# A change to a kernel

A Trainium2 kernel in Tile for eight cores. Each change is traced through the code before it is run; then its result is given, and at the end why.

## The inputs

From the reference program:

~~~python
kernel_name = 'mk_conv_preact_d2_conv_nhwc96_bfefe8'
~~~

The reference program's inputs, by name, type and shape, before any split over the cores:

~~~text
x: bfloat16 [8, 64, 64, 96]
L0_conv_in_proj_w: bfloat16 [384, 96]
L0_conv_conv_w: bfloat16 [192, 1, 3, 3]
L0_conv_conv_b: bfloat16 [192]
L0_conv_x_proj_w: bfloat16 [4, 38, 192]
L0_conv_dt_proj_w: bfloat16 [4, 192, 6]
L0_conv_dt_proj_b: bfloat16 [4, 192]
L0_conv_A_logs: bfloat16 [768, 16]
L0_conv_Ds: bfloat16 [768]
L0_conv_ln_g: bfloat16 [192]
L0_conv_ln_b: bfloat16 [192]
L0_conv_out_proj_w: bfloat16 [96, 192]
L1_conv_W1: bfloat16 [384, 96]
L1_conv_b1: bfloat16 [384]
L1_conv_W2: bfloat16 [96, 384]
L1_conv_b2: bfloat16 [96]
L1_conv_coef: bfloat16 [384, 3]
~~~

## The kernel

This version passes the check below. Parts that the changes do not touch are left out, as marked.

~~~python
import numpy as np
import ml_dtypes
import concourse.bass as bass
from concourse import mybir
from concourse.libnrt import PhysicalAddress, get_dma_mask_from_physical, logical_to_physical_core_id
BF = mybir.dt.bfloat16
F32 = mybir.dt.float32
A = mybir.AluOpType
AF = mybir.ActivationFunctionType
PSUM = bass.MemoryType.PSUM
def input_shard_spec():
    return {"x": (("core_a", "core_b", "hbm"), None, None, None)}
def _resample():
    n = 128
    r = np.ones(n)
    r[33:96] = 0.0
    up = np.zeros((n, 64))
    for j in range(64):
        z = np.zeros(n)
        z[2 * j] = 1.0
        up[:, j] = np.fft.ifft(np.fft.fft(z) * 2 * r).real
    r[32] = 0.5
    r[96] = 0.5
    dn = np.zeros((64, n))
    for j in range(n):
        z = np.zeros(n)
        z[j] = 1.0
        dn[:, j] = np.fft.ifft(np.fft.fft(z) * r).real[::2]
    return up, dn
def _consts():
    up, dn = _resample()
    c = np.zeros((128, 840), np.float32)
    c[:, 0:128] = np.eye(128)
    c[0:64, 128:256] = up.T
    c[64:128, 128:256] = up.T
    c[:, 256:320] = dn.T
    m = -np.ones((128, 192), np.float32)
    m[np.arange(128), np.arange(128)] += 192
    c[:, 320:512] = m
    c[:, 512:576] = m[:, 128:192]
    m = -np.ones((128, 192), np.float32)
    m[np.arange(64), 128 + np.arange(64)] += 192
    m[64 + np.arange(64), 128 + np.arange(64)] += 192
    c[:, 576:768] = m
    c[:, 768:832] = m[:, 128:192]
    c[np.arange(128), 832 + np.arange(128) % 8] = 1.0
    g = np.zeros((96, 96), np.float32)
    for i in range(96):
        for j in range(96):
            if i // 3 == j // 3:
                g[i, j] = 1.0 / 3.0
    return c.astype(ml_dtypes.bfloat16), g
def kernel(tc, ins, outs):
    nc = tc.nc
    V, S, G, T = nc.vector, nc.scalar, nc.gpsimd, nc.tensor
# ... lines 56 to 60 left out
    bc_d = nc.dram_tensor("bc_scratch", (4, 2, 38, 2048), BF)
    cb_d = nc.dram_tensor("cb_scratch", (4, 2048), BF)
    HL = 2048
    def small(pool, src, shape, name, rearr=None, f32=True, eng=None):
        t = pool.tile(shape, BF, name=name + "_b")
        (eng or nc.sync).dma_start(out=t[:], in_=src)
        if not f32:
            return t
        t2 = pool.tile(shape, F32, name=name)
        G.tensor_copy(t2[:], t[:])
        return t2
    with tc.tile_pool(name="res", bufs=1) as res:
        wcm = tc.tile_pool(name="w", bufs=1)
        wp = wcm.__enter__()
        xv = x.rearrange("b h w c -> (b h w) c")
        pcm = tc.tile_pool(name="pro", bufs=1)
        pp = pcm.__enter__()
        K = res.tile([128, 840], BF, name="K")
        x_sb = pp.tile([128, 32, 96], BF, name="x_sb")
        xpix = xv.rearrange("(p j) c -> p j c", p=128)
        win = pp.tile([128, 3, 96], BF, name="win")
        wr = pp.tile([128, 96], BF, name="wr")
        wi = ins["L0_conv_in_proj_w"]
        cw_m = wp.tile([128, 9], BF, name="cw_m")
        cw_r = wp.tile([128, 9], BF, name="cw_r")
# ... lines 86 to 95 left out
        ident = K[:, 0:128]
        UT = K[:, 128:256]
        DT = K[:, 256:320]
        Cm = K[:, 320:576]
        Cr = K[:, 576:832]
        G96 = res.tile([96, 96], F32, name="G96")
        nc.sync.dma_start(out=G96[:], in_=gd[:, :])
        nc.gpsimd.dma_start(out=K[:, 128:840], in_=cd[:, 128:840])
        sel8 = K[:, 832:840]
        ones = res.tile([128, 128], BF, name="ones")
        V.memset(ones[:], 1.0)
        sz_m = res.tile([128, 4096], BF, name="sz_m")
        sz_r = res.tile([128, 4096], BF, name="sz_r")
        Ym = res.tile([128, 4096], BF, name="Ym")
        Yr = res.tile([128, 4096], BF, name="Yr")
        WG = res.tile([128, 4, 96], BF, name="WG")
        G.memset(WG[:], 0.0)
        W1T = res.tile([96, 384], BF, name="W1T")
        W2T = res.tile([128, 3, 96], BF, name="W2T")
        W1n = res.tile([128, 3, 96], BF, name="W1n")
        cb = wp.tile([128, 2], BF, name="cb_b")
        ln = wp.tile([128, 4], BF, name="ln_b")
        dtb_b = wp.tile([128, 6], BF, name="dtb_b")
        Dt_b = wp.tile([128, 6], BF, name="Dt_b")
        Al_b = wp.tile([128, 6, 16], BF, name="Al_b")
# ... lines 121 to 127 left out
        xp = pp.tile([38, 4, 192], BF, name="xp")
        dw = pp.tile([128, 6, 12], BF, name="dw")
        wo = pp.tile([96, 192], BF, name="wo")
        w2 = pp.tile([96, 384], BF, name="w2")
# ... lines 132 to 144 left out
        with nc.allow_non_contiguous_dma(reason="tiny vectors"):
# ... lines 146 to 156 left out
        cbf = wp.tile([128, 2], F32, name="cbf")
        V.tensor_copy(cbf[:], cb[:])
        lnf = res.tile([128, 4], F32, name="lnf")
        V.tensor_copy(lnf[:], ln[:])
        dtb = wp.tile([128, 6], F32, name="dtb")
        V.tensor_copy(dtb[:], dtb_b[:])
        Dtf = wp.tile([128, 6], F32, name="Dtf")
        V.tensor_copy(Dtf[:], Dt_b[:])
        An = wp.tile([128, 96], F32, name="An")
        S.activation(An[:], Al_b[:].rearrange("p t n -> p (t n)"), AF.Exp)
        V.tensor_scalar(An[:], An[:], -1.0, None, A.mult)
        cwf_m = wp.tile([128, 9], F32, name="cwf_m")
        V.tensor_copy(cwf_m[:], cw_m[:])
        cwf_r = wp.tile([128, 9], F32, name="cwf_r")
        V.tensor_copy(cwf_r[:], cw_r[:])
        DD = wp.tile([128, 6, 128], BF, name="DD")
        for t in range(6):
            V.tensor_scalar(DD[:, t, :], ident, Dtf[:, t:t + 1], None, A.mult)
        Un = wp.tile([128, 4096], BF, name="Un")
        Uw = wp.tile([128, 4096], BF, name="Uw")
        Ux = wp.tile([128, 4096], BF, name="Ux")
        XPT_m = wp.tile([128, 4, 38], BF, name="XPT_m")
        XPT_r = wp.tile([128, 4, 38], BF, name="XPT_r")
        G.memset(XPT_r[:], 0.0)
        G.memset(Ux[64:128], 0.0)
        dtT = wp.tile([12, 6, 128], BF, name="dtT")
        Yx = wp.tile([128, 4096], BF, name="Yx")
        with tc.tile_pool(name="psP", bufs=8, space=PSUM) as psP:
            def pst(shape, dt=F32):
                return psP.tile(shape, dt, tag="p", name="pst")
            xT = pp.tile([96, 4096], BF, name="xT")
            xn = pp.tile([96, 66, 66], BF, name="xn")
            G.memset(xn[:], 0.0)
            st = pp.tile([96, 8, 6], F32, name="st")
            for g in range(4):
                pt = pst([96, 8, 128], BF)
                for j in range(8):
                    T.transpose(pt[:, j, :], x_sb[:, g * 8 + j, :], ident)
                S.copy(xT[:].rearrange("c (p j) -> c j p", j=32)[:, g * 8:g * 8 + 8, :], pt[:])
                for m in range(2):
                    V.bn_stats(st[:, 2 * g + m, :], pt[:, 4 * m:4 * m + 4, :].rearrange("c j p -> c (j p)"))
            mv = pp.tile([96, 2], F32, name="mv")
            V.bn_aggr(mv[:], st[:].rearrange("p a b -> p (a b)"))
            eps5 = wp.tile([128, 1], F32, name="eps5")
            V.memset(eps5[:], 1e-5)
            def group_stats(mv, pool, psget, nm):
                e2 = pool.tile([96, 2], F32, name=nm + "e2")
# ... lines 204 to 206 left out
                pg = psget([96, 2])
                T.matmul(pg[:], lhsT=G96[:], rhs=e2[:], start=True, stop=True)
                gm = pool.tile([96, 4], F32, name=nm + "gm")
                V.tensor_copy(gm[:, 0:2], pg[:])
# ... lines 211 to 214 left out
                rs = pool.tile([96, 1], F32, name=nm + "rs")
# ... lines 216 to 219 left out
            wt_nm = pp.tile([128, 9, 96], BF, name="wt_nm")
            wt_nr = pp.tile([128, 9, 96], BF, name="wt_nr")
# ... lines 222 to 224 left out
            wT_m = pp.tile([96, 9, 128], BF, name="wT_m")
            wT_r = pp.tile([96, 9, 128], BF, name="wT_r")
# ... lines 227 to 232 left out
            wzT = pp.tile([96, 256], BF, name="wzT")
# ... lines 234 to 261 left out
            V.tensor_copy(W2T[:], pt[:])
            def nat8(ap, i):
                return ap.rearrange("p (t h w) -> p h w t", t=2, w=32)[:, 8 * i:8 * i + 8]
            xd = pp.tile([76, 2, 4096], BF, name="xd")
            for i in range(8):
# ... lines 267 to 278 left out
                for m in range(2):
                    pc = pst([128, 512])
                    T.matmul(pc[:], lhsT=wzT[:, m * 128:m * 128 + 128], rhs=xn[:, 8 * i + 1:8 * i + 9, 1:65], start=True, stop=True)
                    S.activation((sz_m if m == 0 else sz_r)[:, sl], pc[:], AF.Silu)
                for m in range(2):
                    G.tensor_copy(Uw[:].rearrange("p (a w u h) -> p u h a w", a=2, w=32, u=2)[:, m, 4 * i:4 * i + 4],
                                  Un[:].rearrange("p (u h a w) -> p u h a w", u=2, a=2, w=32)[:, m, 4 * i:4 * i + 4])
                for m in range(2):
                    pc = pst([76, 512])
                    for (W_, U_, pn, fl) in ((XPT_m, Un, 128, True), (XPT_r, Ux, 128, False)):
                        rhs = U_[0:pn, :].rearrange("p (t i) -> p t i", t=2)[:, :, 256 * i:256 * i + 256] if m == 0 else nat8(U_[0:pn, :], i)
                        T.matmul(pc[:], lhsT=W_[0:pn, 2 * m:2 * m + 2, :].rearrange("p a b -> p (a b)"), rhs=rhs, start=fl, stop=not fl)
                    if m == 0:
                        V.tensor_copy(xd[:, 0, :].rearrange("p (t i) -> p t i", t=2)[:, :, 256 * i:256 * i + 256], pc[:].rearrange("p (t i) -> p t i", t=2))
                    else:
                        V.tensor_copy(xd[:, 1, :].rearrange("p (t w h) -> p h t w", t=2, h=32)[:, 4 * i:4 * i + 4], pc[:].rearrange("p (h t w) -> p h t w", t=2, w=64))
                if i in (3, 7):
                    hs = slice((i // 4) * 1024, (i // 4) * 1024 + 1024)
                    nc.sync.dma_start(out=bc_d[0, :, :, hs].rearrange("t r i -> r t i"), in_=xd[0:38, 0, :].rearrange("p (t i) -> p t i", t=2)[:, :, hs])
            nc.sync.dma_start(out=bc_d[2].rearrange("t r i -> r t i"), in_=xd[38:76, 0, :].rearrange("p (t i) -> p t i", t=2))
            for j in range(2):
                nc.sync.dma_start(out=bc_d[1 + 2 * j].rearrange("t r i -> r t i"), in_=xd[38 * j:38 * j + 38, 1, :].rearrange("p (t i) -> p t i", t=2))
        pcm.__exit__(None, None, None)
        HW2 = HL // 2
        def ym_w(t, w0, nw):
            return Ym[:].rearrange("p (u h t w) -> p t w u h", u=2, t=2, w=32)[:, t, w0 // 2:(w0 + nw) // 2]
        chunks = []
        for (t, k) in [(0, 0), (2, 2), (1, 1), (3, 3), (4, 0), (5, 2)]:
            back = k >= 2
            for ci, c in enumerate((1, 0) if back else (0, 1)):
                chunks.append(dict(t=t, k=k, back=back, c=c, ci=ci, mixed=t >= 4, U=Ux if t >= 4 else (Un if k % 2 == 0 else Uw)))
        zc = wp.tile([128, 1], BF, name="zc")
        V.memset(zc[:], 0.0)
        with tc.tile_pool(name="lp", bufs=2) as lp, tc.tile_pool(name="l3", bufs=3) as l3, \
                tc.tile_pool(name="l1", bufs=1) as l1, tc.tile_pool(name="l2", bufs=2) as l2, tc.tile_pool(name="l4", bufs=4) as l4, \
                tc.tile_pool(name="psA", bufs=2, space=PSUM) as psA, tc.tile_pool(name="psY", bufs=1, space=PSUM) as psY:
            def prep_load(q):
                t, k, c = q["t"], q["k"], q["c"]
                q["f"] = f = 1 if q["back"] else 0
                q["cs"] = cs = slice(c * HW2, (c + 1) * HW2)
                nj = 2 if q["mixed"] else 1
                w = 128 // nj
                q["dts"] = d_ = l1.tile([128, 2, HW2], BF, tag="dts", name="dts")
                for j in range(nj):
                    nc.sync.dma_start(out=d_[6 * j:6 * j + 6], in_=bc_d[k + j, :, 0:6, cs].rearrange("t r i -> r t i"))
                if q["ci"] == 0:
                    q["hst"] = lp.tile([128, 16], BF, tag="hst", name="hst")
            def cb_load(q):
                k, cs = q["k"], q["cs"]
                nj = 2 if q["mixed"] else 1
                w = 128 // nj
                q["cbd"] = cbd = lp.tile([128, HW2], BF, tag="cbd", name="cbd")
                for j in range(nj):
                    nc.sync.dma_start(out=cbd[w * j:w * j + w, :], in_=cb_d[k + j:k + j + 1, cs].broadcast_to([w, HW2]))
            def cb_mul(q):
                V.tensor_tensor(q["cbd"][:], q["cbd"][:], q["du"][:, q["f"], :], A.mult)
            def prep(q):
                t, cs, f = q["t"], q["cs"], q["f"]
                kk = 12 if q["mixed"] else 6
                dl = lp.tile([128, 2, HW2], F32, tag="dl", name="dl")
                du = lp.tile([128, 2, HW2], BF, tag="du", name="du")
                d2 = lp.tile([128, HW2], F32, tag="d2", name="d2")
                pd = psY.tile([128, 2, HW2], F32, tag="y", name="pd")
                for p in (f, 1 - f):
                    for i in range(2):
                        sl = slice(i * 512, (i + 1) * 512)
                        T.matmul(pd[:, p, sl], lhsT=dtT[0:kk, t, :], rhs=q["dts"][0:kk, p, sl], start=True, stop=True)
                for p in (f, 1 - f):
                    S.activation(dl[:, p, :], pd[:, p, :], AF.Softplus, bias=dtb[:, t:t + 1])
                Uv = q["U"][:].rearrange("p (t i) -> p t i", t=2)[:, :, cs]
                q.update(dl=dl, du=du, d2=d2, Uv=Uv)
            def prep2(q):
                V.tensor_tensor(q["du"][:], q["dl"][:], q["Uv"], A.mult)
                G.tensor_tensor(q["d2"][:], q["dl"][:, 0, :], q["dl"][:, 1, :], A.add)
            def bcast(dst, q, r, par):
                nj = 2 if q["mixed"] else 1
                w = 128 // nj
                for j in range(nj):
                    if par is None:
                        nc.sync.dma_start(out=dst[w * j:w * j + w], in_=bc_d[q["k"] + j, :, r:r + 1, q["cs"]].rearrange("t r i -> r t i").broadcast_to([w, 2, HW2]))
                    else:
                        nc.sync.dma_start(out=dst[w * j:w * j + w], in_=bc_d[q["k"] + j, par, r:r + 1, q["cs"]].broadcast_to([w, HW2]))
            def ldB(st):
                st["B"] = l3.tile([128, 2, HW2], BF, tag="Bb", name="Bb")
                bcast(st["B"], st["q"], 6 + st["n"], None)
            def ldCf(st):
                st["Cf"] = l3.tile([128, HW2], BF, tag="Cf", name="Cf")
                bcast(st["Cf"], st["q"], 22 + st["n"], st["q"]["f"])
            def ldCs(st):
                st["Cs"] = l3.tile([128, HW2], BF, tag="Cs", name="Cs")
                bcast(st["Cs"], st["q"], 22 + st["n"], 1 - st["q"]["f"])
            def asc(st):
                i = st["q"]["t"] * 16 + st["n"]
                return An[:, i:i + 1]
            def expa(st):
                st["a"] = l3.tile([128, 2, HW2], BF, tag="a", name="a")
                S.activation(st["a"][:], st["q"]["dl"][:], AF.Exp, scale=asc(st))
            def expa2(st):
                st["a2"] = l3.tile([128, HW2], F32, tag="a2", name="a2")
                S.activation(st["a2"][:], st["q"]["d2"][:], AF.Exp, scale=asc(st))
            def mulb(st):
                st["b"] = l3.tile([128, 2, HW2], BF, tag="b", name="b")
                V.tensor_tensor(st["b"][:], st["q"]["du"][:], st["B"][:], A.mult)
            def mule(st):
                f = st["q"]["f"]
                st["e"] = l2.tile([128, HW2], BF, tag="e", name="e")
                G.tensor_tensor(st["e"][:], st["a"][:, 1 - f, :], st["b"][:, f, :], A.mult)
            def mulw(st, eng):
                f = st["q"]["f"]
                st["w"] = l3.tile([128, HW2], BF, tag="w", name="w")
                eng.tensor_tensor(st["w"][:], st["a"][:, f, :], st["Cf"][:], A.mult)
            def pairsum(st):
                s_ = 1 - st["q"]["f"]
                st["S"] = psA.tile([128, HW2], F32, tag="S", name="ps")
                for (src, fl) in ((st["b"][:, s_, :], True), (st["e"][:], False)):
                    for i in range(2):
                        sl = slice(i * 512, (i + 1) * 512)
                        T.matmul(st["S"][:, sl], lhsT=ident, rhs=src[:, sl], start=fl, stop=not fl)
            def carry_in(st):
                q = st["q"]
                st["h"] = l3.tile([128, HW2 + 2], BF, tag="h", name="h")
                c0 = HW2 + 1 if q["back"] else 0
                S.copy(st["h"][:, c0:c0 + 1], zc[:] if q["ci"] == 0 else q["hst"][:, st["n"]:st["n"] + 1])
            def carry_out(st):
                q = st["q"]
                if q["ci"] == 0:
                    c0 = 1 if q["back"] else HW2
                    S.copy(q["hst"][:, st["n"]:st["n"] + 1], st["h"][:, c0:c0 + 1])
            def scan(st):
                q = st["q"]
                init = 0.0 if q["ci"] == 0 else q["hst"][:, st["n"]:st["n"] + 1]
                hm, a2, ps = st["h"][:, 1:HW2 + 1], st["a2"], st["S"]
                if not q["back"]:
                    V.tensor_tensor_scan(hm, a2[:], ps[:], init, A.mult, A.add)
                else:
                    V.tensor_tensor_scan(hm[:, ::-1], a2[:, ::-1], ps[:, ::-1], init, A.mult, A.add)
            def mulz(st):
                hp = st["h"][:, 2:HW2 + 2] if st["q"]["back"] else st["h"][:, 0:HW2]
                st["z"] = l4.tile([128, HW2], BF, tag="z", name="z")
                V.tensor_tensor(st["z"][:], st["w"][:], hp, A.mult)
            def mulv(st):
                st["v"] = l4.tile([128, HW2], BF, tag="v", name="v")
                G.tensor_tensor(st["v"][:], st["h"][:, 1:HW2 + 1], st["Cs"][:], A.mult)
            def ysum(st):
                q = st["q"]
                f, n = q["f"], st["n"]
                if n == 0:
                    q["y"] = psY.tile([128, 2, HW2], F32, tag="y", name="y")
                for (src, p) in ((st["z"], f), (st["v"], 1 - f)):
                    for i in range(2):
                        sl = slice(i * 512, (i + 1) * 512)
                        T.matmul(q["y"][:, p, sl], lhsT=ident, rhs=src[:, sl], start=(n == 0), stop=(n == 15))
            def extras(q):
                t, c, f, cs, y = q["t"], q["c"], q["f"], q["cs"], q["y"]
                w0 = c * 32
                for p in range(2):
                    for i in range(2):
                        sl = slice(i * 512, (i + 1) * 512)
                        gs = slice(c * HW2 + i * 512, c * HW2 + (i + 1) * 512)
                        acc = [(DD[:, t, :], q["Uv"][:, p, sl])]
                        if p == f:
                            acc.append((ident, q["cbd"][:, sl]))
                        if t == 2:
                            acc.append((ident, Ym[:].rearrange("p (t i) -> p t i", t=2)[:, p, gs]))
                        elif t in (1, 3):
                            acc.append((ident, ym_w(p, w0 + 16 * i, 16)))
                        elif t == 5:
                            acc.append((ident, Yx[:].rearrange("p (t i) -> p t i", t=2)[:, p, gs]))
                        for l_, r_ in acc:
                            T.matmul(y[:, p, sl], lhsT=l_, rhs=r_, start=False, stop=False)
            def finish(q):
                t, c, f, cs, y = q["t"], q["c"], q["f"], q["cs"], q["y"]
                w0 = c * 32
                for p in (f, 1 - f):
                    if t in (0, 2):
                        S.copy(Ym[:].rearrange("p (t i) -> p t i", t=2)[:, p, cs], y[:, p, :])
                    elif t in (1, 3):
                        S.copy(ym_w(p, w0, 32), y[:, p, :].rearrange("p (w u h) -> p w u h", u=2, h=32))
                    elif t == 4:
                        S.copy(Yx[:].rearrange("p (t i) -> p t i", t=2)[:, p, cs], y[:, p, :])
                    else:
                        S.copy(Yr[0:64].rearrange("p (t i) -> p t i", t=2)[:, p, cs], y[0:64, p, :])
                        o = Yr[64:128].rearrange("p (u h t w) -> p t w u h", u=2, t=2, w=32)[:, p, w0 // 2:w0 // 2 + 16]
                        i_ = y[64:128, p, :].rearrange("p (w u h) -> p w u h", u=2, h=32)
                        if q is chunks[-1]:
                            V.tensor_copy(o, i_)
                        else:
                            S.copy(o, i_)
            def cb_all():
                BC = l1.tile([128, 2, 4, 256], BF, tag="dts", name="BC")
                for k in range(4):
                    for m in range(2):
                        nc.sync.dma_start(out=BC[:, m, k, :], in_=bc_d[k, k // 2, 6 + 16 * m:22 + 16 * m, :].rearrange("n (b c) -> (n b) c", c=256))
                V.tensor_tensor(BC[:, 0], BC[:, 0], BC[:, 1], A.mult)
                pc = psA.tile([128, HW2], F32, tag="S", name="pc")
                for i in range(2):
                    T.matmul(pc[0:8, i * 512:(i + 1) * 512], lhsT=sel8, rhs=BC[:, 0, 2 * i:2 * i + 2, :].rearrange("p a b -> p (a b)"), start=True, stop=True)
                cbr = BC[0:8, 1]
                S.copy(cbr, pc[0:8, :].rearrange("p (a b) -> p a b", a=4))
                nc.sync.dma_start(out=cb_d[:, :].rearrange("k (b c) -> b k c", c=256), in_=cbr)
            steps = [dict(q=q, n=n, i=i) for i, q in enumerate(chunks) for n in range(16)]
            NS = len(steps)
            def at(fn, i, *a):
                if 0 <= i < NS:
                    fn(steps[i], *a)
            E_ = mybir.EngineType
            with tc.manual_schedule(engines={E_.Activation, E_.DVE, E_.Pool, E_.PE, E_.SP}):
                for q in chunks:
                    q["f"] = 1 if q["back"] else 0
                prep_load(chunks[0])
                prep(chunks[0])
                prep2(chunks[0])
                for s in range(-4, NS + 2):
                    at(ldB, s + 4)
                    at(ldCf, s + 3)
                    at(ldCs, s + 1)
                    at(expa, s + 3)
                    at(expa2, s + 2)
                    at(carry_out, s - 1)
                    at(carry_in, s + 1)
                    at(scan, s)
                    at(mulb, s + 2)
                    at(mulz, s)
                    pw = 0 <= s + 1 < NS and steps[s + 1]["n"] in (5, 9, 13)
                    if not pw:
                        at(mulw, s + 1, V)
                    at(mule, s + 1)
                    if pw:
                        at(mulw, s + 1, G)
                    at(mulv, s - 1)
                    at(pairsum, s + 1)
                    at(ysum, s - 2)
                    if s == 1:
                        chunks[1]["hst"] = chunks[0]["hst"]
                        prep_load(chunks[1])
                    if s == 1:
                        prep(chunks[1])
                    if s == 2:
                        cb_all()
                    if s == 4:
                        prep2(chunks[1])
                        cb_load(chunks[0])
                        cb_load(chunks[1])
                    if s - 2 >= 0 and steps[s - 2]["n"] == 4:
                        i = steps[s - 2]["i"]
                        for m in ((0, 1) if i == 0 else (i + 1,)):
                            if m < len(chunks):
                                cb_mul(chunks[m])
                    if s - 2 >= 0 and steps[s - 2]["n"] == 12:
                        extras(steps[s - 2]["q"])
                    if s - 2 >= 0 and steps[s - 2]["n"] == 8:
                        i = steps[s - 2]["i"] + 2
                        if i < len(chunks):
                            if chunks[i]["ci"] == 1:
                                chunks[i]["hst"] = chunks[i - 1]["hst"]
                            prep_load(chunks[i])
                    if s - 2 >= 0 and steps[s - 2]["n"] == 15:
                        i = steps[s - 2]["i"]
                        finish(chunks[i])
                        if i + 2 < len(chunks):
                            prep(chunks[i + 2])
                            cb_load(chunks[i + 2])
                    if s - 2 >= 0 and steps[s - 2]["n"] == 2:
                        i = steps[s - 2]["i"] + 1
                        if 2 <= i < len(chunks):
                            prep2(chunks[i])
        wcm.__exit__(None, None, None)
        with tc.tile_pool(name="t1", bufs=1) as tp, \
                tc.tile_pool(name="psT", bufs=7, space=PSUM) as psT, tc.tile_pool(name="psG", bufs=1, space=PSUM) as psG:
            def ps(shape):
                return psT.tile(shape, F32, tag="t", name="ps")
            x1 = tp.tile([128, 97, 64], BF, name="x1")
            x_w = tp.tile([64, 64, 96], BF, tag="xF", name="x_w")
            nc.sync.dma_start(out=x_w[:], in_=x.rearrange("b h w c -> (b w) h c"))
            coef_b = tp.tile([128, 3, 3], BF, name="coef_b")
            nc.scalar.dma_start(out=coef_b[:], in_=ins["L1_conv_coef"].rearrange("(j p) k -> p j k", p=128))
            b1_b = tp.tile([128, 3], BF, name="b1_b")
            with nc.allow_non_contiguous_dma(reason="tiny vectors"):
                nc.sync.dma_start(out=b1_b[:], in_=ins["L1_conv_b1"].rearrange("(j p) -> p j", p=128))
            b2bc = tp.tile([97, 96], BF, name="b2bc")
            nc.scalar.dma_start(out=b2bc[96:97], in_=ins["L1_conv_b2"].rearrange("(o c) -> o c", o=1))
            G.memset(x1[64:128], 0.0)
            G.memset(x1[0:64, 96:97, :], 1.0)
            halfc = tp.tile([128, 1], BF, name="halfc")
            G.memset(halfc[:], 0.5)
            epsl = tp.tile([128, 1], F32, name="epsl")
            G.memset(epsl[:], 1e-5 * 192.0 * 192.0)
            coef = tp.tile([128, 3, 3], F32, name="coef")
            G.tensor_copy(coef[:], coef_b[:])
            b1f = tp.tile([128, 3], F32, name="b1f")
            G.tensor_copy(b1f[:], b1_b[:])
            W2a = tp.tile([128, 3, 96], BF, name="W2a")
            W2b = tp.tile([128, 3, 96], BF, name="W2b")
# ... lines 572 to 576 left out
            t3m = tc.tile_pool(name="t3", bufs=3)
            t3 = t3m.__enter__()
            def par(ap, i):
                return ap.rearrange("p (t i) -> p t i", t=2)[:, :, i * 256:(i + 1) * 256]
            def nat(ap):
                return ap.rearrange("p (h w t) -> p t h w", t=2, w=32)
            def thw(ap):
                return ap.rearrange("p (t h w) -> p t h w", t=2, w=32)
            pgr = psG.tile([96, 97], F32, name="pgr")
            def centre(i):
                st = {}
                for m in range(2):
                    yc = ps([128, 512])
                    T.matmul(yc[:], lhsT=Cm[:, 128 * m:128 * m + 128], rhs=par(Ym[:], i), start=True, stop=False)
                    T.matmul(yc[:], lhsT=Cr[:, 128 * m:128 * m + 128], rhs=par(Yr[:], i), start=False, stop=True)
                    sq = t3.tile([128, 512], BF, tag="sq%d" % m, name="sq")
                    S.activation(nat(sq[:]), thw(yc[:]), AF.Square)
                    qt = t3.tile([128, 512], BF, tag="q%d" % m, name="qt")
                    V.tensor_tensor(nat(qt[:]), thw(yc[:]), nat((sz_m if m == 0 else sz_r)[:, i * 512:(i + 1) * 512]), A.mult)
                    st[m] = (sq, qt)
                return st
            def project(i, st):
                for hh in range(2):
# ... lines 600 to 605 left out
                    xr = t3.tile([64, 4, 96], F32, tag="xr", name="xr")
# ... lines 607 to 615 left out
                    sd = t3.tile([64, 4], F32, tag="sd", name="sd")
                    S.activation(sd[:], pp_[:, :, 96], AF.Sqrt, scale=1.0 / 192.0, bias=epsl[0:64, 0:1])
                    rs = t3.tile([64, 4], F32, tag="rs", name="rs")
# ... lines 619 to 621 left out
            def gram(i):
                for h in range(8 * i, 8 * i + 8):
                    T.matmul(pgr[:], lhsT=x1[:, 0:96, h], rhs=x1[:, 0:97, h], start=(h == 0), stop=(h == 63))
# ... lines 625 to 634 left out
            tgm, t2m = tc.tile_pool(name="tg", bufs=1), tc.tile_pool(name="t2", bufs=2)
            tg, t2 = tgm.__enter__(), t2m.__enter__()
            E = tg.tile([64, 128, 96], BF, tag="Eg", name="E")
            upX = tg.tile([97, 128, 128], BF, name="upX")
            G.memset(upX[96:97], 1.0)
            ev = [0]
            def evac(o, i, engs=(0, 1)):
                e = engs[ev[0] % len(engs)]
                ev[0] += 1
                if e == 0:
                    S.copy(o, i)
                elif e == 1:
                    V.tensor_copy(o, i)
                else:
                    G.tensor_copy(o, i)
            for c4 in range(24):
# ... lines 651 to 654 left out
                if c4 == 4:
                    e2 = tp.tile([96, 2], F32, name="e2")
                    dg = tp.tile([96, 96], F32, name="dg")
# ... lines 658 to 662 left out
                    gm2 = tp.tile([96, 4], F32, name="gm2")
# ... lines 664 to 668 left out
                    r2 = tp.tile([96, 1], F32, name="r2")
                    V.reciprocal(r2[:], gm2[:, 3:4])
                    W1p = tp.tile([96, 384], BF, name="W1p")
                    V.tensor_scalar(W1p[:], W1T[:], r2[:, 0:1], None, A.mult)
                    mb = tp.tile([96, 1], BF, name="mb")
                    V.tensor_copy(mb[:], gm2[:, 0:1])
                if c4 == 12:
                    b1p = tp.tile([128, 3], F32, name="b1p")
                    v0 = tp.tile([128, 3], F32, name="v0")
# ... lines 678 to 686 left out
                    GT = tp.tile([97, 96], BF, name="GT")
                    V.tensor_scalar(GT[0:96], pq[:], r2[:, 0:1], None, A.mult)
                    vb = tp.tile([128, 3, 97], BF, name="vb")
# ... lines 690 to 700 left out
            g = tg.tile([128, 96, 128], BF, tag="Eg", name="g")
            def hidden(w4):
                sq = t2.tile([128, 3, 512], BF, tag="sq", name="sq")
                ux = upX[0:96, w4 * 4:w4 * 4 + 4, :].rearrange("p w h -> p (w h)")
                for j in range(3):
                    ph = ps([128, 512])
                    T.matmul(ph[:], lhsT=W1p[:, j * 128:(j + 1) * 128], rhs=ux, start=True, stop=True)
                    if j == 1:
                        hb = t2.tile([128, 512], BF, tag="hb", name="hb")
# ... lines 710 to 714 left out
            def mix(w4, sq):
                pg = ps([128, 4, 96])
                for wj in range(4):
                    for j in range(3):
                        T.matmul(pg[:, wj, :], lhsT=sq[:, j, wj * 128:(wj + 1) * 128], rhs=W2b[:, j, :], start=(j == 0), stop=False)
                    T.matmul(pg[:, wj, :], lhsT=upX[:, w4 * 4 + wj, :], rhs=GT[:], start=False, stop=True)
                evac(g[:, :, w4 * 4:w4 * 4 + 4].rearrange("p c w -> p w c"), pg[:], (1, 1, 0))
# ... lines 722 to 726 left out
            F = tp.tile([128, 96, 64], BF, tag="xF", name="F")
            oT = tp.tile([64, 64, 96], BF, name="oT")
# ... lines 729 to 743 left out
            tem = tc.tile_pool(name="te", bufs=1)
            te = tem.__enter__()
            every = te.tile([64, 8, 6144], BF, name="every")
# ... lines 747 to 764 left out
~~~

## The check

Each version is built for the chip and then run in the instruction-level simulator with its race detector on. The run must end, and the outputs must be finite and agree with the reference within bounds. A version can fail by a data race, a semaphore race, a deadlock, NaN or inf, wrong values, a read of memory that it has not written, or a refusal by the build. The simulator fills memory that was never written with NaN and refuses most reads of bytes that still belong to an earlier tile. Tile gives a tile its slot at its first write; tiles of one tag take their slots in the order in which the code first writes them, while other ready work may be reordered; a deadlock over slots is found when the kernel is built.

## Change 1, to the kernel above

~~~diff
--- before.py
+++ after.py
@@ -43,7 +43,7 @@
     m[64 + np.arange(64), 128 + np.arange(64)] += 192
     c[:, 576:768] = m
     c[:, 768:832] = m[:, 128:192]
-    c[np.arange(128), 832 + np.arange(128) % 8] = 1.0
+    c[np.arange(128), 832 + np.arange(128) // 64 * 4 + np.arange(128) % 4] = 1.0
     g = np.zeros((96, 96), np.float32)
     for i in range(96):
         for j in range(96):
@@ -58,7 +58,8 @@
     gd = nc.inline_tensor(gnp, name="kgroup")
     x = ins["x"]
     out = outs[0]
-    bc_d = nc.dram_tensor("bc_scratch", (4, 2, 38, 2048), BF)
+    bc_d = [[nc.dram_tensor("bc_scratch%d%d" % (k, h), (2, 38, 1024), BF) for h in range(2)] for k in range(4)]
+    dg_d = [nc.dram_tensor("diag_scratch%d" % i, (16, 128, 1024), BF) for i in range(2)]
     cb_d = nc.dram_tensor("cb_scratch", (4, 2048), BF)
     HL = 2048
     def small(pool, src, shape, name, rearr=None, f32=True, eng=None):
@@ -188,6 +189,10 @@
             xn = pp.tile([96, 66, 66], BF, name="xn")
             G.memset(xn[:], 0.0)
             st = pp.tile([96, 8, 6], F32, name="st")
+            zt = pp.tile([128, 1024], BF, name="zt")
+            G.memset(zt[:], 0.0)
+            for i in range(2):
+                nc.sync.dma_start(out=dg_d[i][:, :, :].rearrange("n p f -> p n f"), in_=zt[:].unsqueeze(1).broadcast_to([128, 16, 1024]))
             for g in range(4):
                 pt = pst([96, 8, 128], BF)
                 for j in range(8):
@@ -292,12 +297,17 @@
                         V.tensor_copy(xd[:, 0, :].rearrange("p (t i) -> p t i", t=2)[:, :, 256 * i:256 * i + 256], pc[:].rearrange("p (t i) -> p t i", t=2))
                     else:
                         V.tensor_copy(xd[:, 1, :].rearrange("p (t w h) -> p h t w", t=2, h=32)[:, 4 * i:4 * i + 4], pc[:].rearrange("p (h t w) -> p h t w", t=2, w=64))
-                if i in (3, 7):
-                    hs = slice((i // 4) * 1024, (i // 4) * 1024 + 1024)
-                    nc.sync.dma_start(out=bc_d[0, :, :, hs].rearrange("t r i -> r t i"), in_=xd[0:38, 0, :].rearrange("p (t i) -> p t i", t=2)[:, :, hs])
-            nc.sync.dma_start(out=bc_d[2].rearrange("t r i -> r t i"), in_=xd[38:76, 0, :].rearrange("p (t i) -> p t i", t=2))
-            for j in range(2):
-                nc.sync.dma_start(out=bc_d[1 + 2 * j].rearrange("t r i -> r t i"), in_=xd[38 * j:38 * j + 38, 1, :].rearrange("p (t i) -> p t i", t=2))
+                def put(eng, k, h):
+                    hs = slice(h * 1024, h * 1024 + 1024)
+                    eng.dma_start(out=bc_d[k][h][:, :, :].rearrange("t r i -> r t i"), in_=xd[38 * (k // 2):38 * (k // 2) + 38, k % 2, :].rearrange("p (t i) -> p t i", t=2)[:, :, hs])
+                if i == 3:
+                    put(nc.sync, 0, 0)
+                    put(nc.sync, 2, 0)
+            put(nc.gpsimd, 0, 1)
+            put(nc.gpsimd, 2, 1)
+            for k in (1, 3):
+                for h in range(2):
+                    put(nc.gpsimd, k, h)
         pcm.__exit__(None, None, None)
         HW2 = HL // 2
         def ym_w(t, w0, nw):
@@ -306,7 +316,7 @@
         for (t, k) in [(0, 0), (2, 2), (1, 1), (3, 3), (4, 0), (5, 2)]:
             back = k >= 2
             for ci, c in enumerate((1, 0) if back else (0, 1)):
-                chunks.append(dict(t=t, k=k, back=back, c=c, ci=ci, mixed=t >= 4, U=Ux if t >= 4 else (Un if k % 2 == 0 else Uw)))
+                chunks.append(dict(i=len(chunks), t=t, k=k, back=back, c=c, ci=ci, mixed=t >= 4, U=Ux if t >= 4 else (Un if k % 2 == 0 else Uw)))
         zc = wp.tile([128, 1], BF, name="zc")
         V.memset(zc[:], 0.0)
         with tc.tile_pool(name="lp", bufs=2) as lp, tc.tile_pool(name="l3", bufs=3) as l3, \
@@ -314,53 +324,74 @@
                 tc.tile_pool(name="psA", bufs=2, space=PSUM) as psA, tc.tile_pool(name="psY", bufs=1, space=PSUM) as psY:
             def prep_load(q):
                 t, k, c = q["t"], q["k"], q["c"]
-                q["f"] = f = 1 if q["back"] else 0
                 q["cs"] = cs = slice(c * HW2, (c + 1) * HW2)
                 nj = 2 if q["mixed"] else 1
                 w = 128 // nj
                 q["dts"] = d_ = l1.tile([128, 2, HW2], BF, tag="dts", name="dts")
                 for j in range(nj):
-                    nc.sync.dma_start(out=d_[6 * j:6 * j + 6], in_=bc_d[k + j, :, 0:6, cs].rearrange("t r i -> r t i"))
+                    nc.sync.dma_start(out=d_[6 * j:6 * j + 6], in_=bc_d[k + j][c][:, 0:6, :].rearrange("t r i -> r t i"))
                 if q["ci"] == 0:
                     q["hst"] = lp.tile([128, 16], BF, tag="hst", name="hst")
             def cb_load(q):
                 k, cs = q["k"], q["cs"]
                 nj = 2 if q["mixed"] else 1
                 w = 128 // nj
-                q["cbd"] = cbd = lp.tile([128, HW2], BF, tag="cbd", name="cbd")
+                q["cbd"] = cbd = l1.tile([128, HW2], BF, tag="cbd", name="cbd")
                 for j in range(nj):
                     nc.sync.dma_start(out=cbd[w * j:w * j + w, :], in_=cb_d[k + j:k + j + 1, cs].broadcast_to([w, HW2]))
             def cb_mul(q):
                 V.tensor_tensor(q["cbd"][:], q["cbd"][:], q["du"][:, q["f"], :], A.mult)
-            def prep(q):
-                t, cs, f = q["t"], q["cs"], q["f"]
+            def prep(q, p):
+                t, cs = q["t"], q["cs"]
                 kk = 12 if q["mixed"] else 6
-                dl = lp.tile([128, 2, HW2], F32, tag="dl", name="dl")
-                du = lp.tile([128, 2, HW2], BF, tag="du", name="du")
-                d2 = lp.tile([128, HW2], F32, tag="d2", name="d2")
-                pd = psY.tile([128, 2, HW2], F32, tag="y", name="pd")
-                for p in (f, 1 - f):
-                    for i in range(2):
-                        sl = slice(i * 512, (i + 1) * 512)
-                        T.matmul(pd[:, p, sl], lhsT=dtT[0:kk, t, :], rhs=q["dts"][0:kk, p, sl], start=True, stop=True)
-                for p in (f, 1 - f):
-                    S.activation(dl[:, p, :], pd[:, p, :], AF.Softplus, bias=dtb[:, t:t + 1])
-                Uv = q["U"][:].rearrange("p (t i) -> p t i", t=2)[:, :, cs]
-                q.update(dl=dl, du=du, d2=d2, Uv=Uv)
+                if "dl" not in q:
+                    q["dl"] = lp.tile([128, 2, HW2], F32, tag="dl", name="dl")
+                    q["Uv"] = q["U"][:].rearrange("p (t i) -> p t i", t=2)[:, :, cs]
+                pd = psA.tile([128, HW2], F32, tag="S", name="pd")
+                for i in range(2):
+                    sl = slice(i * 512, (i + 1) * 512)
+                    T.matmul(pd[:, sl], lhsT=dtT[0:kk, t, :], rhs=q["dts"][0:kk, p, sl], start=True, stop=True)
+                S.activation(q["dl"][:, p, :], pd[:], AF.Softplus, bias=dtb[:, t:t + 1])
             def prep2(q):
-                V.tensor_tensor(q["du"][:], q["dl"][:], q["Uv"], A.mult)
+                q["du"] = lp.tile([128, 2, HW2], BF, tag="du", name="du")
+                q["d2"] = lp.tile([128, HW2], F32, tag="d2", name="d2")
+                s_ = 1 - q["f"]
+                for p in (s_, q["f"]):
+                    V.tensor_tensor(q["du"][:, p, :], q["dl"][:, p, :], q["Uv"][:, p, :], A.mult)
                 G.tensor_tensor(q["d2"][:], q["dl"][:, 0, :], q["dl"][:, 1, :], A.add)
+            def transpose_du(q):
+                if q["mixed"]:
+                    return
+                q["duT"] = lp.tile([128, 8, 128], BF, tag="duT", name="duT")
+                pt = psA.tile([128, HW2], F32, tag="S", name="pt")
+                for m in range(8):
+                    T.matmul(pt[:, m * 128:(m + 1) * 128], lhsT=q["du"][:, 1 - q["f"], m * 128:(m + 1) * 128], rhs=ident, start=True, stop=True)
+                S.copy(q["duT"][:], pt[:].rearrange("p (a b) -> p a b", a=8))
+            def scatter(q, g):
+                if q["mixed"]:
+                    return
+                base = dg_d[q["i"] % 2][g]
+                dst = bass.AP(tensor=base.tensor, offset=base.offset, ap=[[1025, 128], [128, 8]])
+                src = bc_d[q["k"]][q["c"]][1 - q["f"], 6 + g:7 + g, :].rearrange("o (b r) -> (o r) b", r=128)
+                with nc.allow_non_contiguous_dma(reason="diagonals"):
+                    nc.sync.dma_start(out=dst, in_=src)
             def bcast(dst, q, r, par):
                 nj = 2 if q["mixed"] else 1
                 w = 128 // nj
                 for j in range(nj):
                     if par is None:
-                        nc.sync.dma_start(out=dst[w * j:w * j + w], in_=bc_d[q["k"] + j, :, r:r + 1, q["cs"]].rearrange("t r i -> r t i").broadcast_to([w, 2, HW2]))
+                        nc.sync.dma_start(out=dst[w * j:w * j + w], in_=bc_d[q["k"] + j][q["c"]][:, r:r + 1, :].rearrange("t r i -> r t i").broadcast_to([w, 2, HW2]))
                     else:
-                        nc.sync.dma_start(out=dst[w * j:w * j + w], in_=bc_d[q["k"] + j, par, r:r + 1, q["cs"]].broadcast_to([w, HW2]))
+                        nc.sync.dma_start(out=dst[w * j:w * j + w], in_=bc_d[q["k"] + j][q["c"]][par, r:r + 1, :].broadcast_to([w, HW2]))
             def ldB(st):
-                st["B"] = l3.tile([128, 2, HW2], BF, tag="Bb", name="Bb")
-                bcast(st["B"], st["q"], 6 + st["n"], None)
+                st["B"] = l3.tile([128, HW2], BF, tag="Bb", name="Bb")
+                bcast(st["B"], st["q"], 6 + st["n"], st["q"]["f"])
+            def ldD(st):
+                st["D"] = l3.tile([128, HW2], BF, tag="D", name="D")
+                if st["q"]["mixed"]:
+                    bcast(st["D"], st["q"], 6 + st["n"], 1 - st["q"]["f"])
+                else:
+                    nc.sync.dma_start(out=st["D"][:], in_=dg_d[st["q"]["i"] % 2][st["n"]])
             def ldCf(st):
                 st["Cf"] = l3.tile([128, HW2], BF, tag="Cf", name="Cf")
                 bcast(st["Cf"], st["q"], 22 + st["n"], st["q"]["f"])
@@ -377,12 +408,16 @@
                 st["a2"] = l3.tile([128, HW2], F32, tag="a2", name="a2")
                 S.activation(st["a2"][:], st["q"]["d2"][:], AF.Exp, scale=asc(st))
             def mulb(st):
-                st["b"] = l3.tile([128, 2, HW2], BF, tag="b", name="b")
-                V.tensor_tensor(st["b"][:], st["q"]["du"][:], st["B"][:], A.mult)
+                q = st["q"]
+                st["b"] = l3.tile([128, HW2], BF, tag="b", name="b")
+                V.tensor_tensor(st["b"][:], q["du"][:, q["f"], :], st["B"][:], A.mult)
+                if q["mixed"]:
+                    st["bs"] = l2.tile([128, HW2], BF, tag="bs", name="bs")
+                    V.tensor_tensor(st["bs"][:], q["du"][:, 1 - q["f"], :], st["D"][:], A.mult)
             def mule(st):
                 f = st["q"]["f"]
                 st["e"] = l2.tile([128, HW2], BF, tag="e", name="e")
-                G.tensor_tensor(st["e"][:], st["a"][:, 1 - f, :], st["b"][:, f, :], A.mult)
+                G.tensor_tensor(st["e"][:], st["a"][:, 1 - f, :], st["b"][:], A.mult)
             def mulw(st, eng):
                 f = st["q"]["f"]
                 st["w"] = l3.tile([128, HW2], BF, tag="w", name="w")
@@ -390,7 +425,13 @@
             def pairsum(st):
                 s_ = 1 - st["q"]["f"]
                 st["S"] = psA.tile([128, HW2], F32, tag="S", name="ps")
-                for (src, fl) in ((st["b"][:, s_, :], True), (st["e"][:], False)):
+                if not st["q"]["mixed"]:
+                    for m in range(8):
+                        sl = slice(m * 128, (m + 1) * 128)
+                        T.matmul(st["S"][:, sl], lhsT=st["q"]["duT"][:, m, :], rhs=st["D"][:, sl], start=True, stop=False)
+                for (src, fl) in ((st.get("bs"), True), (st["e"], False)):
+                    if src is None:
+                        continue
                     for i in range(2):
                         sl = slice(i * 512, (i + 1) * 512)
                         T.matmul(st["S"][:, sl], lhsT=ident, rhs=src[:, sl], start=fl, stop=not fl)
@@ -464,11 +505,12 @@
                             V.tensor_copy(o, i_)
                         else:
                             S.copy(o, i_)
+            BC = l1.tile([128, 2, 4, 256], BF, tag="BC", name="BC")
+            def cb_ld(k):
+                for m in range(2):
+                    for h in range(2):
+                        nc.sync.dma_start(out=BC[64 * h:64 * h + 64, m, k, :], in_=bc_d[k][h][k // 2, 6 + 16 * m:22 + 16 * m, :].rearrange("n (b c) -> (n b) c", c=256))
             def cb_all():
-                BC = l1.tile([128, 2, 4, 256], BF, tag="dts", name="BC")
-                for k in range(4):
-                    for m in range(2):
-                        nc.sync.dma_start(out=BC[:, m, k, :], in_=bc_d[k, k // 2, 6 + 16 * m:22 + 16 * m, :].rearrange("n (b c) -> (n b) c", c=256))
                 V.tensor_tensor(BC[:, 0], BC[:, 0], BC[:, 1], A.mult)
                 pc = psA.tile([128, HW2], F32, tag="S", name="pc")
                 for i in range(2):
@@ -485,11 +527,20 @@
             with tc.manual_schedule(engines={E_.Activation, E_.DVE, E_.Pool, E_.PE, E_.SP}):
                 for q in chunks:
                     q["f"] = 1 if q["back"] else 0
-                prep_load(chunks[0])
-                prep(chunks[0])
-                prep2(chunks[0])
+                for q in chunks:
+                    if q["ci"] == 1:
+                        q["hst"] = None
+                q = chunks[0]
+                prep_load(q)
+                for g_ in range(16):
+                    scatter(q, g_)
+                for p in (1 - q["f"], q["f"]):
+                    prep(q, p)
+                prep2(q)
+                transpose_du(q)
                 for s in range(-4, NS + 2):
                     at(ldB, s + 4)
+                    at(ldD, s + 3)
                     at(ldCf, s + 3)
                     at(ldCs, s + 1)
                     at(expa, s + 3)
@@ -499,7 +550,7 @@
                     at(scan, s)
                     at(mulb, s + 2)
                     at(mulz, s)
-                    pw = 0 <= s + 1 < NS and steps[s + 1]["n"] in (5, 9, 13)
+                    pw = 0 <= s + 1 < NS and steps[s + 1]["q"]["mixed"] and steps[s + 1]["n"] in (5, 11)
                     if not pw:
                         at(mulw, s + 1, V)
                     at(mule, s + 1)
@@ -508,40 +559,38 @@
                     at(mulv, s - 1)
                     at(pairsum, s + 1)
                     at(ysum, s - 2)
-                    if s == 1:
-                        chunks[1]["hst"] = chunks[0]["hst"]
-                        prep_load(chunks[1])
-                    if s == 1:
-                        prep(chunks[1])
-                    if s == 2:
+                    if 2 <= s < 6:
+                        cb_ld(s - 2)
+                    if s == 7:
                         cb_all()
-                    if s == 4:
-                        prep2(chunks[1])
-                        cb_load(chunks[0])
-                        cb_load(chunks[1])
-                    if s - 2 >= 0 and steps[s - 2]["n"] == 4:
-                        i = steps[s - 2]["i"]
-                        for m in ((0, 1) if i == 0 else (i + 1,)):
-                            if m < len(chunks):
-                                cb_mul(chunks[m])
-                    if s - 2 >= 0 and steps[s - 2]["n"] == 12:
-                        extras(steps[s - 2]["q"])
-                    if s - 2 >= 0 and steps[s - 2]["n"] == 8:
-                        i = steps[s - 2]["i"] + 2
-                        if i < len(chunks):
-                            if chunks[i]["ci"] == 1:
-                                chunks[i]["hst"] = chunks[i - 1]["hst"]
-                            prep_load(chunks[i])
-                    if s - 2 >= 0 and steps[s - 2]["n"] == 15:
-                        i = steps[s - 2]["i"]
-                        finish(chunks[i])
-                        if i + 2 < len(chunks):
-                            prep(chunks[i + 2])
-                            cb_load(chunks[i + 2])
-                    if s - 2 >= 0 and steps[s - 2]["n"] == 2:
-                        i = steps[s - 2]["i"] + 1
-                        if 2 <= i < len(chunks):
-                            prep2(chunks[i])
+                    if s < 2:
+                        continue
+                    if s - 2 >= NS:
+                        continue
+                    i, n, q = steps[s - 2]["i"], steps[s - 2]["n"], steps[s - 2]["q"]
+                    nq = chunks[i + 1] if i + 1 < len(chunks) else None
+                    if n == 8:
+                        cb_load(q)
+                    if n == 10:
+                        cb_mul(q)
+                    if n == 12:
+                        extras(q)
+                    if nq is not None:
+                        if n == 1:
+                            if nq["ci"] == 1:
+                                nq["hst"] = q["hst"]
+                            prep_load(nq)
+                        scatter(nq, n)
+                        if n == 4:
+                            prep(nq, 1 - nq["f"])
+                        if n == 8:
+                            prep(nq, nq["f"])
+                        if n == 10:
+                            prep2(nq)
+                        if n == 11:
+                            transpose_du(nq)
+                    if n == 15:
+                        finish(q)
         wcm.__exit__(None, None, None)
         with tc.tile_pool(name="t1", bufs=1) as tp, \
                 tc.tile_pool(name="psT", bufs=7, space=PSUM) as psT, tc.tile_pool(name="psG", bufs=1, space=PSUM) as psG:
~~~

### Trace

1. The diff in order:
- `_consts`: selector columns 832..839 become `p // 64 * 4 + p % 4`.
- `bc_d` becomes 4x2 DRAM tensors (2,38,1024); `dg_d` adds two of (16,128,1024).
- `zt` (pool `pp`) is zeroed and broadcast into `dg_d`.
- `put` replaces the `bc_d` stores, some on `nc.gpsimd`.
- `chunks` get an index `i`.
- Pool changes: `cbd` lp to l1; `Bb` and `b` halved; new `D` (l3), `bs` (l2), `duT` (lp), `BC` (l1, own tag).
- `prep` takes one `p` and writes psA tag "S" instead of psY "y"; `prep2` creates `du`, `d2` and works per half.
- `transpose_du`, `scatter`, `ldD` are new; `mulb`, `mule`, `pairsum` are altered.
- `cb_ld` splits the loads of `cb_all`; the loop order is rewritten for one chunk of lookahead.

2. Selector. `cb_ld` puts row n, block b of half h at partition `64*h + 4*n + b`. Partition 0 gives column 0, 67 gives 4+3=7, 127 gives 7. The product's column index is h*4+b, which is the 256-wide block of `cb_d`. This agrees.

3. Stores. At i==3 the `xd[:, 0, :]` columns 0..1023 of each t are written (256*4), for rows 0..75, so `put(0,0)` and `put(2,0)` read written data. The others follow i==7. k=3 reads rows 38..75, plane 1, as the removed code did. Shapes are [38,2,1024] on both sides. Each half that is read later has a writer: k 0..3 by h 0..1.

4. Diagonals. Is the hand-built destination inside its slab? The maximum is 127*1025 + 7*128 = 131071, the last element of 128*1024. Element (r,b) lands at row r, column 128b+r, and the source gives B[128b+r]. Off-diagonals are zero from `zt`. Parity: chunk i+1 writes the other `dg_d` from the one chunk i reads. Scatter g for the next chunk is issued at n=g, its `ldD` at the trip with n=11 for g=0, after it. The named DRAM tensors carry the dependency as `bc_d` does, so address and order close.

5. Loop order and slots. For nq: dts load n=1, `prep` n=4 and 8, `prep2` n=10, `transpose_du` n=11. First `expa` of nq is at n=11, `expa2` and `mulb` at n=12, `pairsum` at n=13. Every producer is issued earlier. PSUM tag "S" has two slots of two banks: `pd` takes the slot of a tile whose scan was already issued, and its reader `S.activation` follows its matmuls at once. psY now holds only `y`, released by `finish` at n=15 before the next `ysum` n==0. `cbd` with one slot is loaded at n=8, multiplied at 10, read at 12. `D` with three slots: `ldD(s+3)` takes the slot of D(s), whose `pairsum` was issued on trip s-1. No cycle is found. `cb_all` at s=7 follows loads at s=2..5, and `cb_load` starts at s=10.

6. Does `pairsum` keep both terms? It writes `st["S"][:, sl]` in eight 128-column pieces, each `start=True`, then adds `e` with start=False over 512 columns. m=0..3 share a bank. The Trainium skill (PSUM) says a `first_mm` matmul clears the written-bits of the whole 2 KiB bank in the quadrants it writes. Trip m=0 sets 0..127; m=1 clears those and sets 128..255; after m=3 only 384..511 remain set. Then `e` overwrites columns 0..383 and adds only on 384..511; the second bank repeats this with m=4..7. Three quarters of the product term are lost in every non-mixed step, if the kernel runs on a chip. `transpose_du` uses the same starts but nothing accumulates there, so it is right.

7. Space during the loop, bytes per partition. Pools res, wp and all l-pools are open together.
- res: K 1680, G96 384, ones 256, sz_m/sz_r/Ym/Yr 32768, WG 768, W1T 768, W2T 576, W1n 576, lnf 16: 37792.
- wp: Un/Uw/Ux/Yx 32768, DD 1536, dtT 1536, XPT 608, An 384, Al_b 192, the remaining small tiles 206: 37230 at least.
- lp: (dl 8192 + du 4096 + d2 4096 + duT 2048 + hst 32)*2 = 36928.
- l3: (Bb, D, Cf, Cs, b, w at 2048 each = 12288, a 4096, a2 4096, h 2052)*3 = 67596.
- l1: dts 4096 + cbd 2048 + BC 4096 = 10240.
- l2: (e + bs)*2 = 8192. l4: (z + v)*4 = 16384.
Sum: 214362.

8. Against the limit. The Trainium skill (SBUF) gives 224 KiB active less 16 KiB of descriptor scratch, about 208 KiB, that is 212992. The excess is 1370 before padding and before any unseen wp tile. Does the earlier version fit the same count? l3 had Bb and b at 4096 (73740), l1 only dts (4096), l2 only e (4096), lp cbd in the place of duT: 210266, which fits with 2726 to spare. The growth is -6144 + 6144 + 4096 = 4096, more than the spare room. Tags `bs` and `duT` are never busy for the same chunk kind, yet tags own separate slots until their pool closes, so that does not shrink the sum.

9. Remaining operands. `G.tensor_tensor` in `mule` reads SBUF only; PSUM is read by S and V; `e` is indexed later as `src[:, sl]` on the tile, which is legal slicing. Matmul `lhsT` bf16 128x128 and `rhs` 128x128 are within one bank.

10. Weighing. Two faults stand on every schedule: the SBUF total passes 208 KiB in the build, and on a chip the bank-wide clear loses most of the paired term. The build comes first. The uncertainty is the exact usable size. Forecast: refusal for lack of space, with wrong values as the next candidate.

Verdict before the run: the build refuses it (chance of passing: 6 in 100).

### Result

The version was refused by the build.

~~~text
ValueError: Not enough space for pool "l4" with 16 kb per partition, max_allocated=0 in MemoryType.SB. There was 14.09375 kb per partition left
Pool allocated at kernel.py:360
~~~

## Trying a fix

Steps 7 and 8 found it: pool "l4" (`z`, `v`) needs 16 KiB, 14.09375 remain, so 1952 bytes are missing. Folding `BC` into the `cbd` slot frees 2048; their uses are disjoint. Step 6's fault in `pairsum` needs one start per bank, so it is mended too.

~~~diff
--- before.py
+++ after.py
@@ -429,5 +429,5 @@
                     for m in range(8):
                         sl = slice(m * 128, (m + 1) * 128)
-                        T.matmul(st["S"][:, sl], lhsT=st["q"]["duT"][:, m, :], rhs=st["D"][:, sl], start=True, stop=False)
+                        T.matmul(st["S"][:, sl], lhsT=st["q"]["duT"][:, m, :], rhs=st["D"][:, sl], start=(m % 4 == 0), stop=False)
                 for (src, fl) in ((st.get("bs"), True), (st["e"], False)):
                     if src is None:
@@ -506,5 +506,5 @@
                         else:
                             S.copy(o, i_)
-            BC = l1.tile([128, 2, 4, 256], BF, tag="BC", name="BC")
+            BC = l1.tile([128, 2, 4, 256], BF, tag="cbd", name="BC")
             def cb_ld(k):
                 for m in range(2):
~~~

The shared slot stays 4096 bytes, leaving 96 to spare. `BC` is first written at s=2 and its last uses are issued at s=7; `cb_load` starts at s=10, so no slot cycle arises. In `pairsum`, m=0 and m=4 clear each bank, the other pieces overwrite under clear bits, and `e` then adds everywhere. The hand-built diagonal pattern and its tracked dependencies remain the main risk, since no run has reached them. Chance of passing: 80 in 100.

The patched version passed the check.

The run confirms that the pools now fit and that the outputs agree with the reference; the patched version was not run on a chip. The patch cures both faults. Neither hunk was run alone, so the need for `start=(m % 4 == 0)` rests on the written-bits rule. The shared slot adds no order that was not there: `cb_load` reads `cb_d` and follows the store of `cb_all`, the last use of `BC`, anyway. By the count, three slots for `z` would also free 2048 bytes; that was not run.

## Why change 1 failed

The deciding rule is the message's: a pool must fit into what the pools already open leave of the SBUF. The usable limit of roughly 208 KiB is the Trainium skill's (SBUF page). Before the change `BC` borrowed the `dts` slot and the pools had no `bs` tag. Without the growth of 4096 bytes, 2144 would have been spare.

On a chip. The build refuses this version, so no program exists and nothing reaches a chip.

The trace in hindsight. The forecast was right. Steps 7 and 8 hold and decided it. Without `l4` the count is 197978; with a limit of about 212,800 the message implies about 198,400, so about 400 bytes would be padding or unprinted tiles. That is why the shortage was larger than the counted excess of 1370. The message does not print the usable size itself, and step 10's doubt about it is settled only so far as the verdict needs: the room was too small.

Step 6's second fault was not run here, since the build stopped first. By the Trainium skill's PSUM page, `start=True` on each 128-column piece would lose three quarters of the product term in every non-mixed step.

To carry over. When a change gives a buffer its own tag instead of a borrowed one, or adds tags to pools open together, add up every open pool in bytes, slots included, against the usable SBUF.
